# Seeding the first Strassen output in PSUM, with re-cut PSUM pools and new pacing of the product units and the weight-form builder

A Trainium2 kernel in Tile, reviewed for correctness before it was run.

## The reference

~~~python
import numpy as np
import jax
import jax.numpy as jnp
def _softmax(x, axis=-1):
    return jax.nn.softmax(x, axis=axis)
def _gelu(x):
    return jax.nn.gelu(x, approximate=True)
def _silu(x):
    return jax.nn.silu(x)
def _sigmoid(x):
    return jax.nn.sigmoid(x)
def _layernorm(x, axis=-1, eps=1e-5):
    m = jnp.mean(x, axis=axis, keepdims=True)
    v = jnp.var(x, axis=axis, keepdims=True)
    return (x - m) / jnp.sqrt(v + eps)
def _scatter_add(tgt, idx, src, axis=0):
    return tgt.at[idx].add(src)
def _segment_sum(src, seg, n):
    return jax.ops.segment_sum(src, seg, n)
kernel_name = 'mk_conv_seq_d1_conv_nchw512_10f044'
def setup_inputs(seed: int = 0):
    np.random.seed(seed)
    _w = jnp.asarray
    def _rec_inputs():
        import jax
        import jax.numpy as jnp
        _gk = jax.random.key(seed)
        x = 7.22e-05 + 1 * jax.random.normal(jax.random.fold_in(_gk, 1), (16, 512, 32, 32), jnp.float32)
        return x
    x = _rec_inputs()
    def _L0_conv_setup():
        import jax, jax.numpy as jnp
        import numpy as np
        NUM_HEADS = 4
        NUM_GROUPS = 8
        EPS = 1e-05
        key = jax.random.key(seed)
        ks = jax.random.split(key, 4)
        b, c, h, w = (16, 512, 32, 32)
        x = jax.random.normal(ks[0], (b, c, h, w), dtype=jnp.float32)
        norm_gamma = jnp.ones((c,), dtype=jnp.float32)
        norm_beta = jnp.zeros((c,), dtype=jnp.float32)
        qkv_w = jax.random.normal(ks[1], (3 * c, c), dtype=jnp.float32) * c ** (-0.5)
        qkv_b = jnp.zeros((3 * c,), dtype=jnp.float32)
        proj_w = jax.random.normal(ks[2], (c, c), dtype=jnp.float32) * c ** (-0.5)
        proj_b = jnp.zeros((c,), dtype=jnp.float32)
        return {'x': x, 'norm_gamma': norm_gamma, 'norm_beta': norm_beta, 'qkv_w': qkv_w, 'qkv_b': qkv_b, 'proj_w': proj_w, 'proj_b': proj_b}
    _L0_conv_all = _L0_conv_setup()
    _L0_conv_in = {k: v for k, v in _L0_conv_all.items() if k in ('norm_gamma', 'norm_beta', 'qkv_w', 'qkv_b', 'proj_w', 'proj_b', )}
    del _L0_conv_all
    return {
        "x": x,
        "L0_conv_norm_gamma": _L0_conv_in["norm_gamma"],
        "L0_conv_norm_beta": _L0_conv_in["norm_beta"],
        "L0_conv_qkv_w": _L0_conv_in["qkv_w"],
        "L0_conv_qkv_b": _L0_conv_in["qkv_b"],
        "L0_conv_proj_w": _L0_conv_in["proj_w"],
        "L0_conv_proj_b": _L0_conv_in["proj_b"],
    }
def reference(x, L0_conv_norm_gamma, L0_conv_norm_beta, L0_conv_qkv_w, L0_conv_qkv_b, L0_conv_proj_w, L0_conv_proj_b):
    import jax
    import jax.numpy as jnp
    def _L0_conv_ref(x, norm_gamma, norm_beta, qkv_w, qkv_b, proj_w, proj_b):
        import jax, jax.numpy as jnp
        import numpy as np
        NUM_HEADS = 4
        NUM_GROUPS = 8
        EPS = 1e-05
        b, c, h, w = x.shape
        nh = NUM_HEADS
        dh = c // nh
        n = h * w
        xg = x.reshape(b, NUM_GROUPS, -1)
        mu = jnp.mean(xg, axis=-1, keepdims=True)
        var = jnp.var(xg, axis=-1, keepdims=True)
        xn = ((xg - mu) * jax.lax.rsqrt(var + EPS)).reshape(b, c, h, w)
        xn = xn * norm_gamma[:, None, None] + norm_beta[:, None, None]
        qkv = jnp.einsum('oc,bchw->bohw', qkv_w, xn) + qkv_b[:, None, None]
        q, k, v = jnp.split(qkv, 3, axis=1)
        def to_heads(t):
            return t.reshape(b, nh, dh, n).transpose(0, 1, 3, 2)
        q, k, v = (to_heads(q), to_heads(k), to_heads(v))
        scale = dh ** (-0.5)
        attn = jax.nn.softmax(jnp.einsum('bhnd,bhmd->bhnm', q, k) * scale, axis=-1)
        out = jnp.einsum('bhnm,bhmd->bhnd', attn, v)
        out = out.transpose(0, 1, 3, 2).reshape(b, c, h, w)
        out = jnp.einsum('oc,bchw->bohw', proj_w, out) + proj_b[:, None, None]
        return x + out
    def _gn(v, G=32, eps=1e-5):
        B_, C_, H_, W_ = v.shape
        g = v.reshape(B_, G, C_ // G, H_, W_)
        m = jnp.mean(g, axis=(2, 3, 4), keepdims=True)
        s = jnp.var(g, axis=(2, 3, 4), keepdims=True)
        return ((g - m) / jnp.sqrt(s + eps)).reshape(v.shape)
    def _ln_c(v, eps=1e-6):
        m = jnp.mean(v, axis=1, keepdims=True)
        s = jnp.var(v, axis=1, keepdims=True)
        return (v - m) / jnp.sqrt(s + eps)
    def _ln_t(v, eps=1e-5):
        m = jnp.mean(v, axis=-1, keepdims=True)
        s = jnp.var(v, axis=-1, keepdims=True)
        return (v - m) / jnp.sqrt(s + eps)
    def _to_tokens(v):
        B_, C_, H_, W_ = v.shape
        return v.reshape(B_, C_, H_ * W_).transpose(0, 2, 1)
    def _from_tokens(t, like):
        B_, C_, H_, W_ = like.shape
        return t.transpose(0, 2, 1).reshape(B_, C_, H_, W_)
    x = _L0_conv_ref(x, L0_conv_norm_gamma, L0_conv_norm_beta, L0_conv_qkv_w, L0_conv_qkv_b, L0_conv_proj_w, L0_conv_proj_b)
    return x
~~~

## The kernel before

This version passed the check below.

Parts that the change does not touch are left out, as marked.

~~~python
import math
from contextlib import ExitStack, nullcontext
import concourse.bass as bass
import concourse.tile as tile
from concourse import mybir
from concourse.bass import ds, ts
from concourse.masks import make_identity
from concourse._compat import with_exitstack
F32 = mybir.dt.float32
I32 = mybir.dt.int32
AF = mybir.ActivationFunctionType
ALU = mybir.AluOpType
AX = mybir.AxisListType
P = 128
HEADS = 4
GROUPS = 8
EPS = 1e-5
BLK = 32
HALF = 512
LIMIT = 1e20
URGENT = 40
class Norm:
    def __init__(self, nc, gn, ps, avg, neghalf, gamma, beta, ncc, n, tags=("acc", "acc")):
        self.tags = tags
        self.nc, self.gn, self.ps, self.avg, self.neghalf = nc, gn, ps, avg, neghalf
# ... lines 26 to 30 left out
    def chunk_steps(self, mv, x, c):
        nc = self.nc
        st = self.gn.tile([P, self.n // HALF, 6], F32, tag="st", name="st")
# ... lines 34 to 42 left out
    def group_steps(self, mv, first=0, sign=1.0):
        nc, gn, k = self.nc, self.gn, mv.shape[1]
        t = {}
        def tile_(n):
            t[n] = gn.tile([P, k], F32, tag=n, name=n)
            return t[n]
        def bank(n):
            tag = self.tags[n == "pv"]
            t[n] = self.ps.tile([P, HALF], F32, tag=tag, name=n)[:, :k]
# ... lines 52 to 69 left out
    def shift(self, mu, sc, first=0):
        nc, k = self.nc, mu.shape[1]
        t = self.gn.tile([P, k], F32, tag="t", name="t")
        self.pin(nc.vector.tensor_mul(t, mu, sc))
        sh = self.gn.tile([P, k], F32, tag="sh", name="sh")
# ... lines 75 to 96 left out
):
    nc = tc.nc
    B, C, N = x.shape
    NCC = C // P
    NH2 = N // HALF
    NB = N // P
    GC = C // GROUPS
    SCALE = 1.0 / math.sqrt(C // HEADS)
    assert C // HEADS == P and P % GC == 0 and GC % 32 == 0 and NCC == 4 and NH2 == 2
    dims = (B, C, N, NCC, NH2, NB, GC, SCALE)
    const = ctx.enter_context(tc.tile_pool(name="const", bufs=1))
    avg = const.tile([P, P], F32, name="avg")
    neghalf = const.tile([P, NCC], F32, name="neghalf")
    gamma_sb = const.tile([P, NCC], F32, name="gamma_sb")
    beta_sb = const.tile([P, NCC], F32, name="beta_sb")
    qkb_sb = const.tile([P, 2 * NCC], F32, name="qkb_sb")
    vb_sb = const.tile([P, NCC], F32, name="vb_sb")
    projb_sb = const.tile([P, NCC], F32, name="projb_sb")
    flag = const.tile([1, 1], I32, name="flag")
# ... lines 116 to 124 left out
FACTORS = {
# ... lines 126 to 128 left out
SLOTS = {
# ... lines 130 to 132 left out
PARTS = (4, 3)
KC = 2
Q = 256
OUTER = ((1, 5), (2, 6), (7, 4), (3,))
ORDER = (1, 2, 6, 5, 7, 4, 3)
THIRDS = ((7, 8), (5, 2), (3, 4), (0, 1), (11, 6), (13, 10), (9,), (14, 12))
# ... lines 139 to 141 left out
RAW_B = {7: (0, 2), 8: (1, 0), 10: (1, 1), 13: (0, 1)}
RAW_A = {3: (1, 0), 4: (2, 1), 5: (2, 0), 9: (0, 1)}
FORMS_B = {
# ... lines 145 to 151 left out
FORMS_A = (
# ... lines 153 to 157 left out
PLACES = (
# ... lines 159 to 161 left out
BIASED = {0: (0, -1), 5: (2, 1), 14: (0, 1), 12: (2, 1)}
HOMES = "ABABABCABABABACB"
OLD = 4
LATE = 6
BUILD_A = (
    (3, "o", (0,), True), (4, "v", (4,), True), (6, "o", (0,), False), (7, None, (0,), True),
)
BUILD_B = (
# ... lines 170 to 173 left out
FLOW = (2, 2) + (2, 3, 2) * 15 + (1, 2)
FOLLOWS = {
    5: (8,), 7: (9,), 8: (10,), 9: (11,), 10: (12,), 11: (13,), 12: (14, 15),
}
FIRST_UNITS = (
    1, 0, 1, 1, 1, 2, 1, 2, 2, 1, 1, 2, 3, 2, 3, 3, 2, 2, 3, 4, 3, 4, 4, 3, 3, 4, 4, 4, 4,
)
def fast_path(ctx, tc, x, sources, out, consts, flag, dims):
# ... lines 182 to 185 left out
    HC = C // 2
    PAIRS = HEADS // 2
    DRAM, PSUM = bass.MemoryType.DRAM, bass.MemoryType.PSUM
    one = ctx.enter_context(tc.tile_pool(name="one", bufs=1))
    wpool = ctx.enter_context(tc.tile_pool(name="w", bufs=2))
    xpool = ctx.enter_context(tc.tile_pool(name="x", bufs=KC))
    tpool = ctx.enter_context(tc.tile_pool(name="t", bufs=1))
    rpool = ctx.enter_context(tc.tile_pool(name="r", bufs=1))
    qkpool = ctx.enter_context(tc.tile_pool(name="qk", bufs=PAIRS))
    vpool = ctx.enter_context(tc.tile_pool(name="v", bufs=3))
    opool = ctx.enter_context(tc.tile_pool(name="o", bufs=HEADS + 2))
    ppool = ctx.enter_context(tc.tile_pool(name="p", bufs=3))
    lpool = ctx.enter_context(tc.tile_pool(name="l", bufs=1))
    upool = ctx.enter_context(tc.tile_pool(name="u", bufs=2))
    ypool = ctx.enter_context(tc.tile_pool(name="y", bufs=4))
    gn = ctx.enter_context(tc.tile_pool(name="gn", bufs=2))
    dpool = ctx.enter_context(tc.tile_pool(name="rows", bufs=4, space=DRAM))
    kept = ctx.enter_context(tc.tile_pool(name="kept", bufs=1, space=DRAM))
    ps_s = ctx.enter_context(tc.tile_pool(name="ps_s", bufs=2, space=PSUM))
    ps_o = ctx.enter_context(tc.tile_pool(name="ps_o", bufs=1, space=PSUM))
    ps_a = ctx.enter_context(tc.tile_pool(name="ps_a", bufs=2, space=PSUM))
    spans = one.tile([BLK, B * HEADS], F32, name="spans")
    ones = one.tile([BLK, 1], F32, name="ones")
    table = one.tile([P, 2, BLK], F32, name="table")
# ... lines 210 to 212 left out
    def load_x(b, chunks=range(NCC)):
        for c in chunks:
            if c % KC == 0:
                xw[b, c // KC] = xpool.tile([P, KC, N], F32, tag="x", name=f"x_{b}_{c // KC}")
            xs[b, c] = xw[b, c // KC][:, c % KC, :]
            for half in range(NH2 if b == 0 else 1):
                i = ts(half, HALF) if b == 0 else ds(0, N)
                eng = nc.gpsimd if b > 0 else nc.scalar if half == 1 else nc.sync
                dma = eng.dma_start(xs[b, c][:, i], x[b, ts(c, P), i])
                if b > 0:
                    tc.keep_in_program_order(dma)
    home = {
        h: tpool.tile([P, 4, HALF], F32, tag=f"home{h}", name=f"home_{h}") for h in "AB"
    }
    load_x(0)
    primer = one.tile([BLK, 1], F32, name="primer")
# ... lines 229 to 238 left out
    def stats_steps(b, c):
        mean, spread_ = table[:, 0, c : c + 1], table[:, 1, c : c + 1]
        t = {}
        def first():
            if b == 1 and c < KC:
                if c == 0:
                    beside["junk"] = opool.tile([P, N], F32, tag="o", name="junk_1")
                t["junk"] = beside["junk"]
            else:
                t["junk"] = lpool.tile([P, N], F32, tag="tt", name=f"junk_{b}_{c}")
            sums = t["sums"] = gn.tile([P, 3], F32, tag="st", name=f"sums_{b}_{c}")
# ... lines 250 to 260 left out
    def stats_group(b):
# ... lines 262 to 265 left out
        def gather():
            t["all"] = lpool.tile([P, N], F32, tag="tt", name=f"groups_{b}")
# ... lines 268 to 277 left out
        def scale():
            back = t["all"][:, 8 * BLK : 10 * BLK].rearrange("p (s j) -> p s j", s=2)
            v.transpose(back, t["both"].unsqueeze(2).to_broadcast([P, 2, BLK]))
            sc = gn.tile([P, NCC], F32, tag="sc", name="sc")
            v.tensor_mul(sc, back[:, 1, k], gamma_sb)
            sh = norm.shift(back[:, 0, k], sc)
            for c in range(NCC):
                scaled[b, c] = sc, sh, c
        def part(n, step):
            with tc.issue_after(added[b - 1, 1, n].ins), tc.high_priority(URGENT):
                step()
# ... lines 289 to 293 left out
    def halves(tiles, prefix):
# ... lines 295 to 299 left out
        for n in ("t2", "t3", "t4"):
            if prefix == "x":
                t = tpool.tile([P, KC, HALF], F32, tag="f", bufs=3, name=f"x{n}")
                b[n] = [t[:, k] for k in range(KC)]
                continue
            b[n] = [
                tpool.tile([P, HALF], F32, tag=f"{prefix}{n}{k}", name=f"{prefix}{n}{k}")
# ... lines 307 to 309 left out
        return b
    def sums_of_b(b, rows=(1, 2, 3), chunks=range(KC)):
        def sub(o, i, j):
            for k in chunks:
# ... lines 314 to 327 left out
    def raw_blocks(site):
# ... lines 329 to 338 left out
        }
    def load_block(dst, src):
        to = dst.rearrange("p (r k) d -> p r k d", k=KC)
        for k in range(KC):
# ... lines 343 to 346 left out
    for site in (*range(PAIRS), "proj", "v"):
        for g, group in enumerate(OUTER):
            for t, m in enumerate(PARTS):
                store[site, g, t] = kept.tile(
                    [P, len(group), m, P], F32, name=f"kept_{site}_{g}_{t}"
                )
    def stage_blocks(site):
# ... lines 354 to 356 left out
        for i in range(3):
            t = opool.tile([P, N], F32, tag="o", name=f"st_{site}_{i}")
# ... lines 359 to 366 left out
    def group_weights(site, g, first):
# ... lines 368 to 370 left out
        w = [
            (lpool if own else wpool).tile(
# ... lines 373 to 412 left out
    def inner_of(t):
        return {
            f"a{c + 1}{k + 1}": t[:, :, k, c, :] for k in range(KC) for c in range(2)
        }
    def keep_factors(site, groups, t, sums, eng):
        a = inner_of(t)
        s1, s2, s4 = sums
# ... lines 420 to 434 left out
    def stage_v():
        beside["v"] = vpool.tile([P, 4, HALF], F32, tag="v", name="wv")
        for i, n in enumerate(("a11", "s1", "a12", "s2")):
            wv[n] = beside["v"][:, i].rearrange("p (k m) -> p k m", m=HC)
        for n in ("a21", "a22", "s4"):
            t = ypool.tile([P, HALF], F32, tag="y", name=f"wv_{n}")
# ... lines 441 to 449 left out
    def keep_kept(site, part, eng):
        if site == "v":
            t = rpool.tile([P, 4, HALF], F32, tag=f"r{part}", name=f"kv_tt_{part}")
            tt = t[:, :2].rearrange("p s (f d) -> p s f d", d=P)
            beside["s4"] = t[:, 2].rearrange("p (f d) -> p f d", d=P)
        else:
            tt = lpool.tile([P, 2, 4, P], F32, tag="tt", name=f"kproj_tt_{part}")
        if part == 0 and site == "proj":
            beside["s4"] = ypool.tile([P, HALF], F32, tag="y", name=f"k{site}_s4").rearrange(
# ... lines 459 to 474 left out
    def stage_proj():
        for n, block in raw_blocks("proj").items():
            nc.sync.dma_start(wv[n], block.rearrange("(k p) m -> p k m", p=P))
    def sum_proj():
        nc.vector.tensor_add(wv["s1"], wv["a21"], wv["a22"])
# ... lines 480 to 482 left out
    ahead, inner_kept = {}, {}
# ... lines 484 to 486 left out
    def strassen(name, mm, out_, width=HALF, upper_first=False, copy=None):
        t = {}
        def bank(which):
            return ps_a.tile([P, HALF], F32, tag=which, name=f"{name}_{which}")
        def kept_copy(n):
            t[n] = upool.tile(
                [P, HALF], F32, tag=n, bufs=1 if n == "u3" else 2, name=f"{name}_{n}"
            )
            with tc.high_priority(URGENT):
                (copy or nc.scalar.copy)(t[n][:, :width], t["x"][:, :width], *(
                    () if copy is None else (int(n == "u3"),)
                ))
        def p1():
            t["x"] = bank("x")
            mm(t["x"], 1, True)
            kept_copy("p1")
        def p2():
            own = upper_first
            acc = ps_s.tile([P, HALF], F32, tag="s", name=f"{name}_z") if own else bank("y")
            mm(acc, 2, True)
            out_("c11", acc, t["p1"])
        def p6():
            mm(t["x"], 6, False)
            kept_copy("u2")
        def p5():
            t["y"] = bank("y")
            mm(t["y"], 5, True)
        def p7():
            mm(t["x"], 7, False)
            kept_copy("u3")
            out_("c22", t["y"], t["u3"])
        def p4():
            mm(t["x"], 4, False)
            out_("c21", t["x"])
        def p3():
            mm(t["y"], 3, False)
            out_("c12", t["y"], t["u2"])
# ... lines 524 to 526 left out
    def two_levels(name, site, b, blocks, finish, sums="make", homes="BBBB", prepare=None):
        R = results_of[name] = {}
# ... lines 529 to 535 left out
        def sum_tile(g, m):
            k = int(m[1]) - 1
            if homes[g] == "C":
                if k % 2 == 0:
                    pairs[g] = ppool.tile([P, N], F32, tag="p", name=f"{name}_{g}_{m}")
# ... lines 541 to 550 left out
        def make_sum(g, m):
# ... lines 552 to 567 left out
            if sums == "keep":
                t = dpool.tile([P, n, Q], F32, tag=f"{m}_{g}", bufs=1, name=f"kept_{m}_{g}")
                inner_kept[b, g, m] = t
                nc.gpsimd.dma_start(t, to)
        def group_units(g):
# ... lines 573 to 585 left out
            def inner(i, m):
                return inner_block(g, i, m)
            def mm(acc, j, first):
                an, bn = FACTORS[j]
                t, slot = SLOTS[an]
# ... lines 591 to 597 left out
            def out_(which, a, c=None):
                row, half = int(which[1]) - 1, int(which[2]) - 1
                if g not in R and opening and g == len(OUTER) - 1:
                    t = opool.tile([P, N], F32, tag="o", name=f"{name}_r{g}")
                    R[g] = t.rearrange("p (i r m) -> p i r m", i=1, r=2)
                elif g not in R:
                    R[g] = rpool.tile(
                        [P, 2, 2, HALF], F32, tag=f"r{g % 3}", name=f"{name}_r{g}"
                    )
                dst = R[g][:, :n, row, ts(half, Q)]
                def view(t):
                    return t[:, : n * Q].rearrange("p (i q) -> p i q", q=Q)
                first = opening and g == len(OUTER) - 1
                behind_c22 = first and which == "c11"
                with (
                    tc.high_priority(2 * URGENT if first else URGENT),
                    tc.issue_after(latest["outer"].ins) if behind_c22 else nullcontext(),
                ):
                    if c is None:
                        nc.scalar.copy(dst, view(a))
                    else:
                        latest["outer"] = nc.vector.tensor_add(dst, view(a), view(c))
            p1, p2, p6, p5, p7, p4, p3 = strassen(f"{name}_{g}", mm, out_, n * Q)
            def unit(*steps):
                def one():
                    for f in steps:
                        f()
                    with placed():
                        for _ in range(min(len(pending), 2 if g == len(OUTER) - 1 else 1)):
                            pending.pop(0)()
                return one
            def end():
# ... lines 630 to 646 left out
            ]
        def first_sums(groups=(0,)):
            for g in groups:
                for m in ("t1", "t2") if (b, site) == (0, 1) else ("t1", "t2", "t3", "t4"):
# ... lines 651 to 719 left out
    def head_tiles(b, pair):
        if (b, pair) in qw:
            return
        qw[b, pair] = [
            qkpool.tile([P, KC, N], F32, tag=f"qk{of}", name=f"qk{of}_{b}_{pair}")
            for of in range(2)
        ]
        for of, st in enumerate((qs, ks)):
            for r in range(KC):
                st[b, KC * pair + r] = qw[b, pair][of][:, r, :]
    def qk_groups(b, pair):
        def finish(which, r, a, c):
            of, half = int(which[1]) - 1, int(which[2]) - 1
# ... lines 733 to 743 left out
    def v_units(b, jj):
        def mm(acc, i, first):
            wi, bn = wv[FACTORS[i][0]], FACTORS[i][1]
            for k in range(KC):
# ... lines 748 to 756 left out
        def out_(which, a, c=None):
            pair, half = int(which[1]) - 1, int(which[2]) - 1
            if (b, pair) not in vs:
                vs[b, pair] = vpool.tile([P, 2, NB, P], F32, tag="v", name=f"v_{b}_{pair}")
# ... lines 761 to 769 left out
    def v_groups(b):
        rows = {}
        def finish(which, h, a, c):
            pair, half = int(which[1]) - 1, int(which[2]) - 1
            t = ypool.tile([P, HALF], F32, tag="y", name=f"vt_{b}_{pair}_{h}_{half}")
# ... lines 775 to 778 left out
    def turn_v(b, pair, half, h, t, rows):
        which = half
        if (b, pair) not in vs:
            vs[b, pair] = vpool.tile(
# ... lines 783 to 785 left out
        u = ypool.tile([P, HALF], F32, tag="y", name=f"vu_{b}_{pair}_{h}_{half}")
# ... lines 787 to 790 left out
        if h == 0:
            rows[which] = dpool.tile(
# ... lines 793 to 806 left out
    def thirds(b):
# ... lines 808 to 824 left out
        def make_forms(G):
# ... lines 826 to 829 left out
            forms[G] = tpool.tile([P, KC, 2, W3], F32, tag="f", bufs=3, name=f"f_{b}_{G}")
# ... lines 831 to 844 left out
        def make_sum(G, m):
# ... lines 846 to 868 left out
            if m in ("t2", "t4"):
                i = 2 * (m == "t4")
                t = dpool.tile(
# ... lines 872 to 881 left out
        def load_weights(G, t):
            p, g = parts(G)
            m, n = PARTS[t], size(G)
            wts[G, t] = wpool.tile([P, 2, m, P], F32, tag=f"w{t}", name=f"w{t}_{b}_{G}")
# ... lines 886 to 889 left out
        def sum_weights(G):
            p, g = parts(G)
            if first and G >= LATE:
                w = [wts[G, t] for t in range(2)]
                inner_weights(w, size(G))
                for t in range(2):
                    nc.sync.dma_start(store3[p, g, t], w[t][:, : size(G)])
        def evict(dst, src, row, G):
            p, g = parts(G)
            n = size(G)
# ... lines 900 to 927 left out
        def group_units(G):
            p, g = parts(G)
            n = size(G)
            group = THIRDS[g]
            def mm(acc, j, start):
                an, bn = FACTORS[j]
                t, slot = SLOTS[an]
# ... lines 935 to 942 left out
            def out_(which, a, c=None):
# ... lines 944 to 949 left out
                if i not in R:
                    R[i] = rpool.tile([P, 3, 2, W3], F32, tag=f"r{i}", name=f"r3_{b}_{i}")
                step = slots[-1] - slots[0] if n > 1 else 1
                dst = R[i][:, slots[0] : slots[-1] + 1 : step, row, ts(half, H3)]
                def view(t):
                    return t[:, : n * H3].rearrange("p (i q) -> p i q", q=H3)
                with tc.high_priority(URGENT):
                    if c is None:
                        evict(dst, view(a), row, G)
                    else:
                        nc.vector.tensor_add(dst, view(a), view(c))
            us = strassen(
                f"t_{b}_{G}", mm, out_, n * H3,
                copy=lambda dst, src, row: evict(dst, src, row, G),
            )
            def before(k):
                def after_(H, kk, f, *args):
                    if H < 2 * count and k == kk:
                        f(H, *args)
                if G == 0 and k == 0:
# ... lines 970 to 984 left out
                H = FOLLOWS.get(G)
# ... lines 986 to 989 left out
            def unit(k):
                def one():
# ... lines 992 to 995 left out
                    if pending:
                        pending.pop(0)[1]()
                    if waiting and late["heads"]:
                        run(waiting)
                        waiting.clear()
# ... lines 1001 to 1005 left out
        def combine(G):
# ... lines 1007 to 1016 left out
            def final(m, n, add, i, j, frees=()):
# ... lines 1018 to 1027 left out
                def v(row):
                    k = KC * p + row
                    if (p, row) not in vts:
                        vts[p, row] = opool.tile([P, N], F32, tag="o", name=f"vt_{b}_{p}_{row}")
# ... lines 1032 to 1074 left out
            elif g == 5:
# ... lines 1076 to 1078 left out
                final(0, 2, True, 0, 11, (0,))
            elif g == 6:
                final(1, 1, False, 10, 9, (10,))
                op(True, 9, 9, 13)
                rows_of_v = {}
# ... lines 1084 to 1086 left out
                alone(0, 1, 9, 1.0)
            elif g == 7:
                final(0, 0, True, 14, 13, (14, 13))
                op(True, 12, 12, 11, (11,))
                final(2, 1, False, 12, 9, (12, 9))
        units = staggered(
            [group_units(G) for G in range(2 * count)], [4 * G for G in range(2 * count)]
        )
        assert sum(FLOW) == len(units)
        sizes = FLOW
        halves_ = []
        for n in sizes:
            halves_.append(units[:n])
            units = units[n:]
        return halves_
    store3, builder = {}, {}
    home_c = tpool.tile([P, 4 * H3], F32, tag="homeC", name="home_C")
    negq = one.tile([P, HEADS], F32, name="negq")
    for p_ in range(PAIRS):
        for g_, group_ in enumerate(THIRDS):
            for t_, m_ in enumerate(PARTS):
                store3[p_, g_, t_] = kept.tile(
# ... lines 1109 to 1111 left out
    forms_kept = {
        (p_, c_): kept.tile([P, len(FORMS_A), KC, P], F32, name=f"kepta_{p_}_{c_}")
        for p_ in range(PAIRS) for c_ in range(2)
    }
    def quads(n):
        t = builder["tiles"]
        return t[n // 4][:, n % 4]
    def take(where):
        if where == "v":
            t = vpool.tile([P, 8, KC, P], F32, tag="v", name="a_v")
# ... lines 1122 to 1124 left out
        while len(tiles) < 3:
            t = opool.tile([P, N], F32, tag="o", name=f"a_o{len(tiles)}")
# ... lines 1127 to 1129 left out
    def form_steps(p, c):
        made = {}
        def load():
            for m, base in enumerate((0, 2 * C, C)):
                nc.scalar.dma_start(
# ... lines 1135 to 1149 left out
        def send(first, last):
            for i in (first, first + 4):
# ... lines 1152 to 1154 left out
                nc.scalar.dma_start(forms_kept[p, c][:, i:e], t)
# ... lines 1156 to 1158 left out
    def load_quads(p, g, c, w, eng):
        group = THIRDS[g]
        if len(group) == 2 and not any(f in RAW_A for f in group):
            eng.dma_start(
                w[:, :, 0:2, :], forms_kept[p, c][:, ds(order_a.index(group[0]), 2)]
            )
            return
        for i, f in enumerate(group):
            if f in RAW_A:
                m, k = RAW_A[f]
# ... lines 1169 to 1198 left out
    def lay_builder():
        def at(head, half, step):
            s, h = divmod(half + 16 * head, 2)
            extras.setdefault((s, h), []).append(step)
        if old == B:
            return
        at(HEADS, 4, lambda: nc.scalar.mul(negq, qkb_sb[:, :HEADS], -1.0))
        chunks = [(p, c) for p in range(PAIRS) for c in range(2)]
        for head, where, firsts, last in BUILD_A:
            if where:
                at(head, firsts[0], lambda where=where: take(where))
            for first in firsts:
                for i, step in zip((0, 4, 5, 9, 10), form_steps(*chunks.pop(0))):
                    at(head, first + i, step)
            if last:
                at(head, 15, builder.clear)
        assert not chunks
        groups = [(0, g) for g in range(LATE)]
        turn = 0
        for run_ in BUILD_B:
# ... lines 1219 to 1239 left out
    def proj_groups(b):
# ... lines 1241 to 1243 left out
        def prepare(which, r):
            o, half = place(which, r)
            own = which == "c12"
            t = ys[which, r] = (tpool if own else ypool).tile(
# ... lines 1248 to 1251 left out
            tc.add_manual_dep(
# ... lines 1253 to 1279 left out
    def score(s, half):
        b, h, j = where(s)
        sc = ps_s.tile([P, HALF], F32, tag="s", name=f"s_{s}_{half}")
# ... lines 1283 to 1286 left out
        if half == 0:
            ps[s] = ppool.tile([P, N], F32, tag="p", name=f"p_{s}")
# ... lines 1289 to 1292 left out
    def running_sum(s, half):
# ... lines 1294 to 1298 left out
        if j == 1:
            if (b, h) not in tot:
                tot[b, h] = lpool.tile([P, N], F32, tag="tot", name=f"tot_{b}_{h}")
# ... lines 1302 to 1306 left out
    def denominators(b, h):
        t = tot.pop((b, h))
        tt = lpool.tile([P, N // BLK, BLK], F32, tag="tt", name=f"tt_{b}_{h}")
        nc.vector.transpose(tt.rearrange("p c m -> p (c m)"), t)
        part = lpool.tile([P, N // BLK], F32, tag="part", name=f"part_{b}_{h}")
        nc.vector.tensor_reduce(part, tt, AX.X, ALU.add)
        l = lpool.tile([BLK, 4, BLK], F32, tag="l", name=f"l_{b}_{h}")
# ... lines 1314 to 1316 left out
        if b * HEADS + h == B * HEADS - 1:
            every = inverse[b, h] = gn.tile([P, BLK], F32, tag="every", name="every")
# ... lines 1319 to 1322 left out
        else:
            nc.vector.transpose(l[:, 3, :], l[:, 2, :])
            r = lpool.tile([BLK, BLK], F32, tag="r", bufs=2, name=f"r_{b}_{h}")
# ... lines 1326 to 1328 left out
        def span():
            worst = lpool.tile([BLK, BLK], F32, tag="worst", name=f"worst_{b}_{h}")
# ... lines 1331 to 1339 left out
    def spread_inverse(b, h, step):
        if step == 0:
            row = rows_of[b, h] = dpool.tile([1, N], F32, tag="row", name=f"row_{b}_{h}")
# ... lines 1343 to 1346 left out
        rinv[b, h] = lpool.tile([P, N], F32, tag="rinv", name=f"rinv_{b}_{h}")
        nc.scalar.dma_start(rinv[b, h], rows_of.pop((b, h)).to_broadcast((P, N)))
    def last_division(b, h):
        every = inverse.pop((b, h))
        inv = lpool.tile([P, N], F32, tag="rinv", name="rinv_last")
# ... lines 1352 to 1363 left out
    def weighted_sum(s, half):
        b, h, j = where(s)
        if j == 0:
            po[half] = ps_o.tile([P, HALF], F32, tag=f"o{half}", name=f"po_{b}_{h}_{half}")
# ... lines 1368 to 1372 left out
        if j == NB - 1:
            if (b, h) not in os_:
                os_[b, h] = opool.tile([P, N], F32, tag="o", name=f"o_{b}_{h}")
            last_eviction[b] = nc.scalar.copy(os_[b, h][:, i], po[half])
        return summed
    def divide(b, h):
        r = rinv.pop((b, h))
        for i in (ts(0, HALF), ts(1, HALF)) if b == B - 1 else (ds(0, N),):
            nc.vector.tensor_mul(os_[b, h][:, i], os_[b, h][:, i], r[:, i])
    def bias_of_v(b, h):
        nc.scalar.activation(os_[b, h], os_[b, h], AF.Identity, bias=vb_sb[:, h : h + 1])
    def spread(plan, units, first, last):
        for i, u in enumerate(units):
            plan[first + i * (last - first) // len(units)].append(u)
    SIZES = {0: (0, 2, 2, 2, 1, 2, 2, 2, 1, 2, 2, 2, 2, 2, 2, 2),
             NB: (2, 2, 2, 1, 2, 2, 2, 1, 2, 2, 1, 2, 2, 2, 1, 2),
             "last 2": (0,) * 14 + (1, 1), "last 3": (1,) * 5 + (0,) * 11,
             "proj": (2, 2, 2, 1, 2, 2, 2, 1, 2, 2, 1, 2, 3, 2, 1, 1),
             NB - 1: (2, 2, 2, 2, 2, 2, 2, 2, 2, 1, 2, 2, 2, 1, 1, 1)}
    halfway, flow = [], []
    def products(plan, units, last, sizes=None):
        spread(plan, [None] * len(units), 0, last or NB)
        sizes = SIZES[sizes or last]
        assert sum(sizes) == len(units)
        for n in sizes:
            halfway.append(units[:n])
            units = units[n:]
    def staggered(lists, starts=None):
        starts = starts or (0, 4, 8, 16)[: len(lists)]
        at = [(a + i, g, u) for g, (a, us) in enumerate(zip(starts, lists))
              for i, u in enumerate(us)]
        return [u for _, _, u in sorted(at, key=lambda t: t[:2])]
    late = {}
    def last_loads(what):
        if what == "x":
            late["y"] = []
            for c in range(NCC):
                if c % KC == 0:
                    two = xpool.tile([P, KC, N], F32, tag="x", name=f"y_{c // KC}")
# ... lines 1412 to 1414 left out
                ):
                    nc.sync.dma_start(t[:, i], x[B - 1, ts(c, P), i])
                late["y"].append(t)
            return
        late["w"] = []
        wide = [
            qkpool.tile([P, KC, N], F32, tag=f"qk{g}", name=f"wl_{g}") for g in range(2)
# ... lines 1422 to 1453 left out
    def last_projection(b):
        y, bl = late["y"], ob[b]
        x_, w_, z_, kept_ = {}, {}, {}, {}
        def mm(acc, r, p, first, ks=range(KC), columns=slice(None)):
            for k in ks:
                latest["product"] = nc.tensor.matmul(
# ... lines 1460 to 1469 left out
        def copy(r, n):
            tag = "p1" if (n, r) == ("u3", 1) else n
            t = upool.tile(
# ... lines 1473 to 1485 left out
        for r in range(2):
            z_[r] = ps_s.tile([P, HALF], F32, tag="s", name=f"lz_{r}")
            mm(z_[r], r, 2, True, (0,))
        for r in range(2):
            w_[r] = ps_o.tile([P, HALF], F32, tag=f"o{r}", name=f"lw_{r}")
            mm(w_[r], r, 3, True, (0,))
        for r in range(2):
            x_[r] = ps_a.tile([P, HALF], F32, tag="x", name=f"lx_{r}")
# ... lines 1494 to 1513 left out
        all_ = gn.tile([1, 1], F32, tag="fine", name="fine")
# ... lines 1515 to 1520 left out
        with tc.issue_after(tested.ins):
            for r in range(2):
                add(0, r, 1, kept_["u2", r], False)
            add(0, 0, 1, w_[0], True)
        for r in range(2):
            mm(x_[r], r, 7, False)
            copy(r, "u3")
            add(1, r, 1, kept_["u3", r], True)
            add(1, r, 0, kept_["u3", r], False)
        mm(w_[1], 1, 3, True, (1,))
        add(0, 1, 1, w_[1], True)
        v = ps_a.tile([P, HALF], F32, tag="y", name="lv_0")
        mm(v, 0, 4, True)
        add(1, 0, 0, v, True)
        t = y[3][:, :HALF]
        for i, (pool, tag) in enumerate(((ps_a, "y"), (ps_s, "s"))):
            v = pool.tile([P, HALF], F32, tag=tag, name=f"lv_1{i}")[:, :Q]
            mm(v, 1, 4, True, columns=ts(i, Q))
            nc.vector.tensor_add(t[:, ts(i, Q)], t[:, ts(i, Q)], v)
        latest["stored"] = nc.sync.dma_start(out[b, ts(3, P), :HALF], t)
    def behind(one, unit):
        with tc.issue_after(one.ins):
# ... lines 1543 to 1545 left out
    def plan_head(b, h):
        plan = [[] for _ in range(NB)]
        halfway.clear()
        if flow and h != 1:
            if h == 0:
                late["heads"] = True
            spread(plan, [None] * 37, 0, NB)
            halfway.extend(flow[:16])
            del flow[:16]
        if h == 0:
            if b > 0:
                if b < old:
                    products(plan, staggered(next_qk.pop()), NB)
                plan[6].append(lambda: o_blocks(b - 1))
                plan[6].append(lambda: sums_of_b(ob[b - 1]))
            else:
                products(plan, staggered(next_qk.pop(), (0, 4, 8, 12)), 0)
                plan[1].append(beside["second head"])
                plan[3].append(lambda: load_x(1, range(KC)))
                for c in range(KC):
                    for half, step in enumerate(stats_steps(1, c)):
                        plan[4 + 2 * c].append(lambda step=step: behind_exp(step))
        elif h == 1:
            if b > 0:
                products(plan, staggered(proj_groups(b - 1), (0, 4, 8, 13)), NB, "proj")
                if flow:
                    halfway[0] = flow.pop() + halfway[0]
            if b + 1 == B:
                plan[0].append(lambda: last_loads("x"))
            else:
                chunks = range(NCC) if b > 0 else range(KC, NCC)
                plan[0].append(lambda: load_x(b + 1, chunks))
                at = (2, 4) if b > 0 else (1, 3)
                spread(plan, [lambda c=c: stats_chunk(b + 1, c) for c in chunks], *at)
                gather, scale = stats_group(b + 1)
                if b == 0:
                    plan[3].append(gather)
                    plan[4].insert(0, scale)
                else:
                    plan[4].insert(0, gather)
# ... lines 1586 to 1602 left out
        elif b + 1 == B:
# ... lines 1604 to 1611 left out
            else:
                os_[b, h] = opool.tile([P, N], F32, tag="o", name=f"o_{b}_{h}")
                products(plan, late["units"], NB, "last 3")
                plan[3].append(lambda: first_terms(b, 0))
                plan[3].append(lambda: o_blocks(b))
                plan[4].append(lambda: first_terms(b, 1))
                plan[5].append(lambda: sums_of_b(ob[b], (2, 3), (0,)))
        elif b + 1 >= old:
            if h == 2:
                flow.extend(thirds(b + 1))
                spread(plan, [None] * 37, 0, NB)
                halfway.extend(flow[:16])
                del flow[:16]
        elif h == 2:
            products(plan, staggered(qk_groups(b + 1, 0)), NB)
            plan[0].insert(2, lambda: x_sums(b + 1, (2,)))
            plan[1].append(lambda: x_sums(b + 1, (3,)))
            if b == 0:
                plan[3].append(lambda: behind(added[0, 2, 2], sum_proj))
                plan[4].append(
                    lambda: behind(added[0, 2, 3], lambda: keep_kept("proj", 0, nc.gpsimd))
                )
        else:
            products(plan, staggered(next_v.pop(), (0, 4, 8, 13)), NB - 1)
            plan[NB - 2].append(lambda: ahead[f"qk_{b + 1}_1"]())
            if b == 0:
                plan[1].append(lambda: keep_kept("proj", 1, nc.gpsimd))
        return plan
    def warm(n, name):
        acc = ps_s.tile([P, HALF], F32, tag="s", name=name)
        for _ in range(n):
            ins = nc.tensor.matmul(acc[:, :P], avg, avg, start=True, stop=True)
            tc.keep_in_program_order(ins)
    def open_image(units):
        pin = tc.keep_in_program_order
        mvs[0] = gn.tile([P, NCC, 2], F32, tag="mv", name="mv_0")
        mean, var = ([mvs[0][:, c, i : i + 1] for c in range(NCC)] for i in range(2))
        act, dve = nc.scalar, nc.vector
        def sum_(o, i, j, add=False, eng=dve):
            return pin((eng.tensor_add if add else eng.tensor_sub)(o, i, j))
        class Chain:
            def __init__(self, first):
                self.c = (first, first + 1)
                self.e = gn.tile([P, 2, 2], F32, tag="e", name=f"e_{first}")
                self.pm = [
                    ps_o.tile([P, HALF], F32, tag=f"o{i}", name=f"pm_{c}")[:, :1]
                    for i, c in enumerate(self.c)
                ]
            def small(self, n, k=2):
                return gn.tile([P, k], F32, tag=n, name=f"{n}_{self.c[0]}")
# ... lines 1662 to 1676 left out
            def product(self):
                bank = ps_s.tile([P, HALF], F32, tag="s", name=f"pe_{self.c[0]}")
# ... lines 1679 to 1711 left out
        def stats_on_vector(c):
            st = gn.tile([P, NH2, 6], F32, tag="st", name=f"st_{c}")
# ... lines 1714 to 1721 left out
        def stats_on_scalar(c):
            junk = lpool.tile([P, N], F32, tag="tt", name="junk_0")
            off = gn.tile([P, 1], F32, tag="off", name="off")
# ... lines 1725 to 1772 left out
        bl = xb[0]
        def urgent(step, *args):
            with tc.high_priority(URGENT):
                step(*args)
# ... lines 1777 to 1816 left out
    with tc.issue_after(opened.ins):
        ahead["qk_0_1"]()
    stage_blocks(1)
    stage_sums(1)
# ... lines 1821 to 1824 left out
    for s in range(steps + 1):
        units = []
        if s < steps:
            b, h, j = where(s)
            if j == 0:
                plan = plan_head(b, h)
            units = plan[j]
            if j == NB - 1 and h == 2 and b + 1 < old:
                next_v.append(v_groups(b + 1))
                next_qk.append(qk_groups(b + 1, 1))
                units.append(ahead[f"v_{b + 1}"])
        if NB < s < steps and s % NB == 1:
            denominators(*where(s - 2)[:2])
# ... lines 1838 to 1867 left out
def general_path(ctx, tc, x, sources, out, consts, dims):
# ... lines 1869 to 1872 left out
    pool = ctx.enter_context(tc.tile_pool(name="g_one", bufs=1))
    work = ctx.enter_context(tc.tile_pool(name="g_two", bufs=2))
    rows = ctx.enter_context(tc.tile_pool(name="g_rows", bufs=NB))
    ps_s = ctx.enter_context(tc.tile_pool(name="g_ps_s", bufs=1, space=bass.MemoryType.PSUM))
    ps_t = ctx.enter_context(tc.tile_pool(name="g_ps_t", bufs=2, space=bass.MemoryType.PSUM))
    ps_a = ctx.enter_context(tc.tile_pool(name="g_ps_a", bufs=2, space=bass.MemoryType.PSUM))
    ident = pool.tile([P, P], F32, name="ident")
    make_identity(nc, ident)
    wqkv = [pool.tile([P, 3 * C], F32, name=f"gw_{c}") for c in range(NCC)]
    wproj = [pool.tile([P, C], F32, name=f"gwp_{c}") for c in range(NCC)]
# ... lines 1883 to 1886 left out
    def product(lhs, rhs):
        acc = ps_a.tile([P, HALF], F32, tag="acc", name="g_acc")
# ... lines 1889 to 1891 left out
    with tc.For_i(0, B, 1) as b:
        xs = [pool.tile([P, N], F32, name=f"gx_{c}") for c in range(NCC)]
        xn = [pool.tile([P, N], F32, name=f"gxn_{c}") for c in range(NCC)]
        vs = [pool.tile([P, C], F32, name=f"gv_{j}") for j in range(NB)]
        q = [pool.tile([P, N], F32, name=f"gq_{w}") for w in range(2)]
        o = [pool.tile([P, N], F32, name=f"go_{h}") for h in range(HEADS)]
        mv = work.tile([P, NCC, 2], F32, tag="mv", name="g_mv")
# ... lines 1899 to 1908 left out
        for h in range(HEADS):
# ... lines 1910 to 1918 left out
            l = work.tile([P, NB], F32, tag="l", name="g_l")
            ps = []
            for pair in range(NB // 2):
                s = ps_s.tile([P, 2, N], F32, tag="s", name="g_s")
# ... lines 1923 to 1928 left out
                nmax = work.tile([P, 2], F32, tag="nmax", name="g_nmax")
                nc.vector.tensor_reduce(nmax, s, AX.X, ALU.max, negate=True)
                nc.scalar.mul(nmax, nmax, SCALE)
                for i in range(2):
                    p = rows.tile([P, N], F32, tag="p", name="g_p")
# ... lines 1934 to 1938 left out
            rinv = work.tile([P, NB], F32, tag="rinv", name="g_rinv")
            nc.vector.reciprocal(rinv, l)
            for qb, p in enumerate(ps):
                nc.scalar.activation(p, p, AF.Identity, scale=rinv[:, qb : qb + 1])
                pT = work.tile([P, NB, P], F32, tag="pT", name="g_pT")
                for g in range(NB // 4):
                    t = ps_t.tile([P, 4, P], F32, tag="t", name="g_t")
# ... lines 1946 to 1948 left out
                acc = ps_a.tile([P, HALF], F32, tag="acc", name="g_po")
# ... lines 1950 to 1957 left out
        for i in range(NCC):
            for half in range(NH2):
                acc = product(lambda c: wproj[c][:, ts(i, P)], lambda c: o[c][:, ts(half, HALF)])
                y = work.tile([P, HALF], F32, tag="y", name="g_y")
# ... lines 1962 to 1966 left out
def kernel(**inputs):
# ... lines 1968 to 1990 left out
    args = [
        nc.dram_tensor(f"in_{n}", v.shape, mybir.dt.from_np(v.dtype), kind="ExternalInput").ap()
        for n, v in arrays.items()
    ]
    args.append(nc.dram_tensor("out_y", (b, c, h * w), F32, kind="ExternalOutput").ap())
# ... lines 1996 to 2000 left out
~~~

## The change

The change drops the SBUF copy of product 1 and the VectorE add that formed c11. ScalarE copies product 1 from bank x into a dedicated bank z, product 2 accumulates onto it there, and one copy evicts the sum. The two former y banks serve the opening image as a double-buffered pool and are then reopened as one y bank and one z bank. A `paced` scheduler replaces the staggered lists so that single-buffered y and z suffice, and the builder's weight DMAs move from the ACT queue to the SP queue.

~~~diff
--- before.py
+++ after.py
@@ -163,16 +163,15 @@
 HOMES = "ABABABCABABABACB"
 OLD = 4
 LATE = 6
 BUILD_A = (
-    (3, "o", (0,), True), (4, "v", (4,), True), (6, "o", (0,), False), (7, None, (0,), True),
+    (3, "o", (0,), True), (4, "v", (1,), True), (6, "o", (0,), False), (7, None, (0,), True),
 )
 BUILD_B = (
     ((8, "v", (3,)), (9, None, (2,))),
     ((10, "o", (3,)), (11, None, (2,))),
     ((12, "v", (3,)), (13, None, (2,))),
 )
-FLOW = (2, 2) + (2, 3, 2) * 15 + (1, 2)
 FOLLOWS = {
     5: (8,), 7: (9,), 8: (10,), 9: (11,), 10: (12,), 11: (13,), 12: (14, 15),
 }
 FIRST_UNITS = (
@@ -203,8 +202,15 @@
     kept = ctx.enter_context(tc.tile_pool(name="kept", bufs=1, space=DRAM))
     ps_s = ctx.enter_context(tc.tile_pool(name="ps_s", bufs=2, space=PSUM))
     ps_o = ctx.enter_context(tc.tile_pool(name="ps_o", bufs=1, space=PSUM))
     ps_a = ctx.enter_context(tc.tile_pool(name="ps_a", bufs=2, space=PSUM))
+    opening_banks = ExitStack()
+    banks = {"first": opening_banks.enter_context(
+        tc.tile_pool(name="ps_y", bufs=2, space=PSUM)
+    )}
+    def other_banks():
+        opening_banks.close()
+        banks["own"] = ctx.enter_context(tc.tile_pool(name="ps_z", bufs=1, space=PSUM))
     spans = one.tile([BLK, B * HEADS], F32, name="spans")
     ones = one.tile([BLK, 1], F32, name="ones")
     table = one.tile([P, 2, BLK], F32, name="table")
     xs, xb, vs, qs, ks, os_, ob = {}, {}, {}, {}, {}, {}, {}
@@ -479,16 +485,22 @@
         nc.vector.tensor_add(wv["s1"], wv["a21"], wv["a22"])
         nc.vector.tensor_sub(wv["s2"], wv["s1"], wv["a11"])
         nc.vector.tensor_sub(wv["s4"], wv["a12"], wv["s2"])
         nc.vector.tensor_sub(wv["s3"], wv["a11"], wv["a21"])
-    ahead, inner_kept = {}, {}
+    ahead, inner_kept, late = {}, {}, {}
     def run(units):
         for u in units:
             u()
-    def strassen(name, mm, out_, width=HALF, upper_first=False, copy=None):
+    def strassen(name, mm, out_, width=HALF, upper_first=False, copy=None, seeded=False):
         t = {}
         def bank(which):
-            return ps_a.tile([P, HALF], F32, tag=which, name=f"{name}_{which}")
+            if which == "x":
+                pool, bufs = ps_a, 2
+            elif seeded:
+                pool, bufs = banks["own"], 1
+            else:
+                pool, which, bufs = banks["first"], "y", 2
+            return pool.tile([P, HALF], F32, tag=which, bufs=bufs, name=f"{name}_{which}")
         def kept_copy(n):
             t[n] = upool.tile(
                 [P, HALF], F32, tag=n, bufs=1 if n == "u3" else 2, name=f"{name}_{n}"
             )
@@ -498,12 +510,25 @@
                 ))
         def p1():
             t["x"] = bank("x")
             mm(t["x"], 1, True)
-            kept_copy("p1")
+            if not seeded:
+                kept_copy("p1")
+                return
+            t["z"] = bank("z")
+            if "seeded" not in late:
+                late["seeded"] = True
+                assert width == HALF
+                mm(t["z"], 1, True)
+            with tc.high_priority(URGENT):
+                nc.scalar.copy(t["z"][:, :width], t["x"][:, :width])
         def p2():
+            if seeded:
+                mm(t["z"], 2, False)
+                out_("c11", t["z"])
+                return
             own = upper_first
-            acc = ps_s.tile([P, HALF], F32, tag="s", name=f"{name}_z") if own else bank("y")
+            acc = ps_s.tile([P, HALF], F32, tag="s", name=f"{name}_z") if own else bank("z")
             mm(acc, 2, True)
             out_("c11", acc, t["p1"])
         def p6():
             mm(t["x"], 6, False)
@@ -616,9 +641,11 @@
                     if c is None:
                         nc.scalar.copy(dst, view(a))
                     else:
                         latest["outer"] = nc.vector.tensor_add(dst, view(a), view(c))
-            p1, p2, p6, p5, p7, p4, p3 = strassen(f"{name}_{g}", mm, out_, n * Q)
+            p1, p2, p6, p5, p7, p4, p3 = strassen(
+                f"{name}_{g}", mm, out_, n * Q, seeded=not (b == 0 and site in range(PAIRS))
+            )
             def unit(*steps):
                 def one():
                     for f in steps:
                         f()
@@ -959,9 +986,9 @@
                     else:
                         nc.vector.tensor_add(dst, view(a), view(c))
             us = strassen(
                 f"t_{b}_{G}", mm, out_, n * H3,
-                copy=lambda dst, src, row: evict(dst, src, row, G),
+                copy=lambda dst, src, row: evict(dst, src, row, G), seeded=True,
             )
             def before(k):
                 def after_(H, kk, f, *args):
                     if H < 2 * count and k == kk:
@@ -1088,18 +1115,9 @@
             elif g == 7:
                 final(0, 0, True, 14, 13, (14, 13))
                 op(True, 12, 12, 11, (11,))
                 final(2, 1, False, 12, 9, (12, 9))
-        units = staggered(
-            [group_units(G) for G in range(2 * count)], [4 * G for G in range(2 * count)]
-        )
-        assert sum(FLOW) == len(units)
-        sizes = FLOW
-        halves_ = []
-        for n in sizes:
-            halves_.append(units[:n])
-            units = units[n:]
-        return halves_
+        return paced([group_units(G) for G in range(2 * count)], 3)
     store3, builder = {}, {}
     home_c = tpool.tile([P, 4 * H3], F32, tag="homeC", name="home_C")
     negq = one.tile([P, HEADS], F32, name="negq")
     for p_ in range(PAIRS):
@@ -1130,9 +1148,9 @@
     def form_steps(p, c):
         made = {}
         def load():
             for m, base in enumerate((0, 2 * C, C)):
-                nc.scalar.dma_start(
+                nc.sync.dma_start(
                     builder["tiles"][m // 2][:, ds(2 * (m % 2), 2)],
                     qkv_wT[:, ds(base + p * Q + c * P, P)].rearrange(
                         "(r k p) d -> p r k d", p=P, k=KC
                     ),
@@ -1151,9 +1169,9 @@
             for i in (first, first + 4):
                 e = min(last, i + 4 if i == first else last)
                 t = builder["tiles"][2 if i % 6 == 0 else 1]
                 t = t[:, : e - i] if i % 6 == 0 else t[:, ds(2, e - i)]
-                nc.scalar.dma_start(forms_kept[p, c][:, i:e], t)
+                nc.sync.dma_start(forms_kept[p, c][:, i:e], t)
         return (
             load, lambda: add(0, 6), lambda: send(0, 6), lambda: add(6, 11), lambda: send(6, 11)
         )
     def load_quads(p, g, c, w, eng):
@@ -1207,9 +1225,9 @@
         for head, where, firsts, last in BUILD_A:
             if where:
                 at(head, firsts[0], lambda where=where: take(where))
             for first in firsts:
-                for i, step in zip((0, 4, 5, 9, 10), form_steps(*chunks.pop(0))):
+                for i, step in zip((0, 4, 7, 11, 14), form_steps(*chunks.pop(0))):
                     at(head, first + i, step)
             if last:
                 at(head, 15, builder.clear)
         assert not chunks
@@ -1388,9 +1406,9 @@
              NB: (2, 2, 2, 1, 2, 2, 2, 1, 2, 2, 1, 2, 2, 2, 1, 2),
              "last 2": (0,) * 14 + (1, 1), "last 3": (1,) * 5 + (0,) * 11,
              "proj": (2, 2, 2, 1, 2, 2, 2, 1, 2, 2, 1, 2, 3, 2, 1, 1),
              NB - 1: (2, 2, 2, 2, 2, 2, 2, 2, 2, 1, 2, 2, 2, 1, 1, 1)}
-    halfway, flow = [], []
+    halfway, flow, carry = [], [], []
     def products(plan, units, last, sizes=None):
         spread(plan, [None] * len(units), 0, last or NB)
         sizes = SIZES[sizes or last]
         assert sum(sizes) == len(units)
@@ -1401,9 +1419,17 @@
         starts = starts or (0, 4, 8, 16)[: len(lists)]
         at = [(a + i, g, u) for g, (a, us) in enumerate(zip(starts, lists))
               for i, u in enumerate(us)]
         return [u for _, _, u in sorted(at, key=lambda t: t[:2])]
-    late = {}
+    def paced(groups, stride):
+        halves_ = [[] for _ in range(stride * len(groups) + 1)]
+        for g, us in enumerate(groups):
+            for k, i in enumerate((0, 1, 1, 2, 2, 3, stride)):
+                at = halves_[stride * g + i]
+                at.insert(1 if k == 0 and len(at) > 1 else len(at), us[k])
+        if stride == 4:
+            carry.append(halves_.pop())
+        return halves_
     def last_loads(what):
         if what == "x":
             late["y"] = []
             for c in range(NCC):
@@ -1528,13 +1554,13 @@
             add(1, r, 1, kept_["u3", r], True)
             add(1, r, 0, kept_["u3", r], False)
         mm(w_[1], 1, 3, True, (1,))
         add(0, 1, 1, w_[1], True)
-        v = ps_a.tile([P, HALF], F32, tag="y", name="lv_0")
+        v = banks["own"].tile([P, HALF], F32, tag="y", name="lv_0")
         mm(v, 0, 4, True)
         add(1, 0, 0, v, True)
         t = y[3][:, :HALF]
-        for i, (pool, tag) in enumerate(((ps_a, "y"), (ps_s, "s"))):
+        for i, (pool, tag) in enumerate(((banks["own"], "z"), (ps_s, "s"))):
             v = pool.tile([P, HALF], F32, tag=tag, name=f"lv_1{i}")[:, :Q]
             mm(v, 1, 4, True, columns=ts(i, Q))
             nc.vector.tensor_add(t[:, ts(i, Q)], t[:, ts(i, Q)], v)
         latest["stored"] = nc.sync.dma_start(out[b, ts(3, P), :HALF], t)
@@ -1554,9 +1580,10 @@
             del flow[:16]
         if h == 0:
             if b > 0:
                 if b < old:
-                    products(plan, staggered(next_qk.pop()), NB)
+                    spread(plan, [None] * 28, 0, NB)
+                    halfway.extend(paced(next_qk.pop(), 3))
                 plan[6].append(lambda: o_blocks(b - 1))
                 plan[6].append(lambda: sums_of_b(ob[b - 1]))
             else:
                 products(plan, staggered(next_qk.pop(), (0, 4, 8, 12)), 0)
@@ -1566,11 +1593,10 @@
                     for half, step in enumerate(stats_steps(1, c)):
                         plan[4 + 2 * c].append(lambda step=step: behind_exp(step))
         elif h == 1:
             if b > 0:
-                products(plan, staggered(proj_groups(b - 1), (0, 4, 8, 13)), NB, "proj")
-                if flow:
-                    halfway[0] = flow.pop() + halfway[0]
+                spread(plan, [None] * 28, 0, NB)
+                halfway.extend([flow.pop() if flow else []] + paced(proj_groups(b - 1), 3))
             if b + 1 == B:
                 plan[0].append(lambda: last_loads("x"))
             else:
                 chunks = range(NCC) if b > 0 else range(KC, NCC)
@@ -1622,18 +1648,22 @@
                 spread(plan, [None] * 37, 0, NB)
                 halfway.extend(flow[:16])
                 del flow[:16]
         elif h == 2:
-            products(plan, staggered(qk_groups(b + 1, 0)), NB)
+            if b == 0:
+                other_banks()
+            spread(plan, [None] * 28, 0, NB)
+            halfway.extend(paced(qk_groups(b + 1, 0), 4))
             plan[0].insert(2, lambda: x_sums(b + 1, (2,)))
             plan[1].append(lambda: x_sums(b + 1, (3,)))
             if b == 0:
                 plan[3].append(lambda: behind(added[0, 2, 2], sum_proj))
                 plan[4].append(
                     lambda: behind(added[0, 2, 3], lambda: keep_kept("proj", 0, nc.gpsimd))
                 )
         else:
-            products(plan, staggered(next_v.pop(), (0, 4, 8, 13)), NB - 1)
+            spread(plan, [None] * 28, 0, NB - 1)
+            halfway.extend(paced(next_v.pop(), 3))
             plan[NB - 2].append(lambda: ahead[f"qk_{b + 1}_1"]())
             if b == 0:
                 plan[1].append(lambda: keep_kept("proj", 1, nc.gpsimd))
         return plan
@@ -1826,9 +1856,12 @@
         units = []
         if s < steps:
             b, h, j = where(s)
             if j == 0:
+                left = carry.pop() if carry else []
                 plan = plan_head(b, h)
+                if left:
+                    halfway[0] = left + halfway[0]
             units = plan[j]
             if j == NB - 1 and h == 2 and b + 1 < old:
                 next_v.append(v_groups(b + 1))
                 next_qk.append(qk_groups(b + 1, 1))
~~~

## The check

The check is the build for the chip, then a run in the instruction-level simulator with its race detector on. The run must end, and the outputs must be finite and agree with the reference within bounds. The ways it can end:

A. it passes
B. a data race: two accesses to the same memory (SBUF, PSUM or DRAM) that nothing orders, a PSUM bank conflict among them
C. a semaphore race: a wait that different increments can meet, or an increment or clear that is not ordered with a wait and can change what the wait sees
D. deadlock or hang: instructions wait on each other for ever, whether the build finds the cycle, the simulator stops, or the run times out
E. NaN or inf turns up in an output or on the way
F. wrong values: finite, but they differ from the reference by more than the check allows
G. a read of memory that was never written or still holds another tile's data, or an access out of bounds
H. the build refuses the kernel: no space, an operand or instruction that the hardware rules do not allow, or a check of the builder such as low-precision accumulation
I. the chip stops the program with an error

## The review, before the run

**Seed in z (highest risk).** `mm(t["z"], 2, False)` adds only where the written bits of z are set, and ScalarE writes do not set them (the Trainium skill, "PSUM — Partial Sum Buffer").
- The only setter is the one-time `mm(t["z"], 1, True)`, guarded by `"seeded" not in late`. Its first caller is group 0 of `qk_groups(1, 0)`. `OUTER[0] = (1, 5)` gives 2 × 256 = 512 columns, so `assert width == HALF` holds and the whole bank is marked on 128 partitions.
- Tag z has one slot, so every later z tile is the same bank. x and y are other banks, and their `first` matmuls clear only their own bits.
- Narrow groups touch a subset.
- The only later clearing write in z is `lv_10` in `last_projection`, after the last seeded group.
- Order is the tracked chain: product 1 into x, ACT copy to z, PE product 2, ACT eviction. The next z tile waits for that eviction.

**Bank count.** ps_s 2, ps_o 2, ps_a now only x 2, ps_y 2: 8. After `other_banks()`, y and z replace ps_y: still 8. ps_y is the last PSUM pool opened, so closing it is in stack order.

**Use after close.** Unseeded groups are image 0's q/k and `v_units`. The q/k units of pair 1 fill the 16 halves of head 0. V of image 0 is needed by head 0's own weighted sums. All are traced before `other_banks()` at image 0, head 2. Image 0's projection runs in image 1 with `site` "proj", so it is seeded. The five `late["units"]` are not shown in full; with the two units of `"last 2"` their count fits one `two_levels` group, which would be seeded.

**Single y and z.** y lives from p5 to p3. At stride 3 a boundary half holds `[g.p4, (g+1).p1, g.p3]`, and the next p5 comes two halves later. z of g was evicted at g's p2, well before the next p1. No cycle over slots follows.

**Counts.**
- `thirds`: 16 groups × 7 = 112 units in 3·16+1 = 49 halves, taken 16 + 16 + 16 + 1, as `FLOW` did.
- In `thirds`, p4 and p3 of each group fall in the same half as before, so `combine` and `pending` keep their timing.
- The new order keeps only one inversion between neighbours, p1 before the previous p3. The old lists for V, the projection and `thirds` already had it. It is new between groups 2 and 3 of q/k pair 1.
- Stride 4 gives 17 halves. The last goes to `carry` and is put in front of head 3.

**Carried p3.** It is traced after `ahead["v_…"]` may have rewritten a home tile. In the Winograd form p3 takes raw b22, and p4, the last t4 reader, stays in half 15 as before. This looks safe, but `FACTORS` is not shown.

**Bias in `thirds`.** The p1 copy used to go through `evict(..., row 0)`. Now the seed copy is plain and c11 goes through `out_` with `c is None`, hence `evict` with row 0. The bias is still applied once.

**Builder.** Offsets (0, 4, 7, 11, 14) from start 1 end at 15, and `builder.clear` is appended after the last send. Start 4 would have reached 18, past the clear. The "o" tiles stay within 6: three outputs plus three builder tiles, and the fourth output waits for the sends. `a_v` may wait for the old V tile, but nothing that V needs depends on it. The SP and ACT queues both take these plain DMAs.

**Numerics and types.** The ScalarE write to PSUM is fp32. The same two terms are added.

**Least trust.** The unseen main loop must accept `halfway` lists of 13 or 14 entries where all were 16 or empty. Head 1 of image 0 already leaves it empty, so some guard exists, but fixed indexing would stop the build. Next come a hidden unseeded `strassen` call after the pool closes, and the reliance on bits kept across tiles of one slot.

Chances: A 73%, B 2%, C 1%, D 7%, E 2%, F 6%, G 3%, H 5%, I 1%.

Forecast: A

## The result

The version passed the check. It also gave the right result on a Trainium2 chip.

## Why

**The written-bits of z.** Product 2 is now issued as `mm(t["z"], 2, False)`, onto data that ScalarE placed there. It adds only where the bits of that bank are set, and the ScalarE copy does not set them.

What makes this right is the one-time `mm(t["z"], 1, True)` under `if "seeded" not in late:`, in front of the copy. The first seeded group is group 0 of `qk_groups(1, 0)`. Its width is two blocks of 256, that is 512 columns, which `assert width == HALF` pins, so the whole bank is marked.

Tag z has one slot, so every later z tile is that bank. Matmuls with a clearing first flag go to x and y, which are other banks. The only later one in z is `lv_10` in `last_projection`, when no seeded group is left.

A slip here would be to drop that matmul, or to let a 256-column group run it. Without it, the bits would be whatever the bank's earlier user left; run at 256 columns, its first flag would clear the bits of the whole bank and set only those 256 columns. Where bits were clear, product 2 would replace product 1 and that c11 would be wrong, with no error. The wrong c11 would be confined to the first writes, since product 2 itself then sets the bits. Not run.

**Order inside z.** The order is PE product 1 into x, ACT copy x to z, PE product 2 onto z, eviction by `out_("c11", t["z"])` (on ScalarE in `two_levels`; in `thirds` by `evict`, whose body is left out). Each step touches the tile of the step before it, so Tile orders them. The next group's z tile waits for the eviction.

**One y and one z slot.** `paced` places the seven units of a group at `(0, 1, 1, 2, 2, 3, stride)`. At stride 3, y is held from half 3g+2 to 3g+3, and the next product 5 comes at 3g+5. z is held from 3g to 3g+1, and the next product 1 comes at 3g+3. In both cases the holder's release stands before the waiter in code order.

The old stagger of four units put the next group's product 2, then in a y bank, before the previous group's product 3. Kept with one y bank for both, it would have put the waiter before the holder's release. Whether that ends in a stall or a deadlock is not shown.

**The change of pools.** There are eight banks before and after: x 2, s 2, o 2, and either two y or one y and one z. `other_banks()` stands before `paced(qk_groups(b + 1, 0), 4)`, so the first seeded unit is traced after `banks["own"]` exists. The flag `not (b == 0 and site in range(PAIRS))` keeps image 0's q/k groups on the opening pool.

**The carried half.** At stride 4 the last of 17 halves goes to `carry`. `left = carry.pop() if carry else []` stands before `plan_head(b, h)`, so head 2 cannot take its own carry. Popped after the call, the last product 3 would have run at the front of head 2, before its y tile was made.

**Counts.** `thirds` gives 3·16+1 = 49 halves, taken as 16, 16, 16 and one `flow.pop()`. `FLOW` also had 49 entries and summed to 112.

**Builder.** The offsets now end at 14. Start 1 ends at half 15, where `builder.clear` is appended last. Had the start stayed at 4, the last send would fall at 18, after the clear.

**Bias.** In `thirds` the seed is a plain copy and c11 passes once through `evict` with row 0, as the p1 copy did before.

**Not settled.** The main loop's handling of shorter `halfway` lists, the body of `evict` and the full `FACTORS` are left out. The pass shows that they fit, not how. A batch that never reaches head 2 of image 0 by that branch would not open the second pool; not run.

## On a chip

The written-bits follow physical PSUM, and on a chip they start in whatever state the previous kernel left them, so a seed that leaned on that state could pass in one place and fail in the other; the Trainium skill, "PSUM — Partial Sum Buffer", states that the bits persist. Here the marking matmul in the code sets the bits itself, and the chip run gave the right result. Chip runs after other kernels were not shown.

## The review in hindsight

The forecast was right. The deciding step was the trace of the seed: "`OUTER[0] = (1, 5)` gives 2 × 256 = 512 columns, so `assert width == HALF` holds and the whole bank is marked", joined with the single slot of tag z and the search for later clearing writes in it. The interval count for y and z at stride 3 closed the slot question, and the builder offsets were checked to the last half.

One statement is loose: "The only setter is the one-time `mm(t["z"], 1, True)`". A matmul without the first flag also sets the bits of the columns it writes, so each product 2 is a setter too. The conclusion stands, because the first product 2 needs the bits already set. The point matters for diagnosis: a missing mark would spoil at most the first use of a column.

The worry about lists of 13 or 14 halves rested on lines left out, and the review said so.

## What to carry to other kernels

When a kernel seeds a PSUM bank from ScalarE or VectorE and accumulates onto it, find the matmul that set the written-bits over the full width, then check that every later tile of that tag is the same bank and that no first-flag matmul clears it in between. When a double-buffered bank becomes single, write out for each tile the unit that opens it and the unit that frees it, and check that the next opener comes after the free in code order. When a fixed size table is replaced by a computed schedule, count the pieces against every place that takes them, including the piece carried over a boundary.
